# A change to a kernel

A Trainium2 kernel in Tile for eight cores. Each change is traced through the code before it is run; then its result is given, and at the end why.

## The inputs

From the reference program:

~~~python
kernel_name = 'mk_xattn_ffn_d1_seqx_r8_928edb'
~~~

The reference program's inputs, by name, type and shape, before any split over the cores:

~~~text
x: bfloat16 [4, 256, 512]
ctx_4096: bfloat16 [4, 1601, 512]
L0_xattn_Wq: bfloat16 [512, 512]
L0_xattn_Wk: bfloat16 [512, 128]
L0_xattn_Wv: bfloat16 [512, 128]
L0_xattn_Wo: bfloat16 [512, 512]
L0_ffn_gate_w: bfloat16 [16, 512]
L0_ffn_u: bfloat16 [896, 512]
L0_ffn_g: bfloat16 [896, 512]
L0_ffn_d: bfloat16 [512, 896]
~~~

## The kernel

This version passes the check below.

~~~python
import numpy as np
import ml_dtypes
from contextlib import ExitStack
from concourse import mybir
BF = mybir.dt.bfloat16
F32 = mybir.dt.float32
I32 = mybir.dt.int32
ACT = mybir.ActivationFunctionType
ALU = mybir.AluOpType
AX = mybir.AxisListType
NK = 1601
NT = 13
NQ = 64
NCH = 2
def input_shard_spec():
    return {
        "x": (("core_a", "core_b"), "hbm", None),
        "ctx_4096": (("core_a", "core_b"), None, None),
    }
def kernel(tc, ins, outs):
    nc = tc.nc
    x = ins["x"][0]
    ctx = ins["ctx_4096"][0]
    Wq, Wk, Wv, Wo = (ins["L0_xattn_" + n] for n in ("Wq", "Wk", "Wv", "Wo"))
    gw, uw, gg, dw = (ins["L0_ffn_" + n] for n in ("gate_w", "u", "g", "d"))
    out = outs[0]
    ev = np.arange(128)
    mask_np = np.stack([((ev // 16) % n == j) * 0.25 for n in (2, 4) for j in range(n)], 1).astype(np.float32)
    sel_np = np.zeros((16, 896), np.float32)
    for e in range(16):
        sel_np[e, e * 56:(e + 1) * 56] = 0.25
    bf = ml_dtypes.bfloat16
    mask_d = nc.inline_tensor(mask_np, name="c_mask")
    ident_d = nc.inline_tensor(np.eye(128, dtype=np.float32).astype(bf), name="c_ident")
    identf_d = nc.inline_tensor(np.concatenate(
        [np.eye(128, dtype=np.float32)], 1), name="c_identf")
    sel_d = nc.inline_tensor(sel_np.astype(bf), name="c_sel")
    PE, ACTE, DVE = mybir.EngineType.PE, mybir.EngineType.Activation, mybir.EngineType.DVE
    with ExitStack() as es:
        cp = es.enter_context(tc.sbuf_pool(name="const", bufs=1))
        wp = es.enter_context(tc.sbuf_pool(name="work", bufs=2))
        ep = es.enter_context(tc.sbuf_pool(name="expp", bufs=4))
        pv = es.enter_context(tc.psum_pool(name="ppv", bufs=1))
        pm = es.enter_context(tc.psum_pool(name="pmi", bufs=2))
        es2 = es.enter_context(ExitStack())
        es3 = es.enter_context(ExitStack())
        ps = es2.enter_context(tc.psum_pool(name="psc", bufs=1))
        x_s = cp.tile([128, 512], BF, name="x_s")
        x_h = cp.tile([128, NCH, 256], BF, name="x_h")
        ctxT = cp.tile([128, 4, 1664], BF, name="ctxT")
        wq_s = cp.tile([128, 4, 512], BF, name="wq_s")
        wqp = cp.tile([128, 4, 4, 8, 16], BF, name="wqp")
        wk_s = cp.tile([128, 4, 128], BF, name="wk_s")
        wv_s = cp.tile([128, 4, 128], BF, name="wv_s")
        wo_s = cp.tile([128, 2, 4, 512], BF, name="wo_s")
        gT = cp.tile([128, 4, 896], BF, name="gT")
        uT = cp.tile([128, 4, 896], BF, name="uT")
        dT = cp.tile([128, 7, 512], BF, name="dT")
        gwT = cp.tile([128, 4, 16], BF, name="gwT")
        mask = cp.tile([128, 6], F32, name="mask")
        ident = cp.tile([128, 128], BF, name="ident")
        identf = cp.tile([128, 128], F32, name="identf")
        sel = cp.tile([16, 896], BF, name="sel")
        kT = cp.tile([128, NT * 128], BF, name="kT")
        vx = cp.tile([128, NT, 8, 32], BF, name="vx")
        RATE, CAP = 1100, 100
        qz = {(ch, n): cp.tile([128, n, 4, NQ], BF, name=f"qz{ch}{n}") for ch, n in ((0, 2), (1, 2), (1, 4))}
        xn = cp.tile([128, 512], BF, name="xn")
        flags = cp.tile([128, NCH, 16], BF, name="flags")
        flags_all = cp.tile([128, 8, NCH * 16], BF, name="flags_all")
        bad = cp.tile([1, 1], I32, name="bad")
        ones = cp.tile([128, 128], BF, name="ones")
        res_s = [[cp.tile([128, 256], BF, name=f"res{c}{h}") for h in range(2)] for c in range(NCH)]
        every_s = [[cp.tile([64, 8, 256], BF, name=f"every{c}{h}") for h in range(2)] for c in range(NCH)]
        every_all = [e[:] for pair in every_s for e in pair]
        xnT = cp.tile([128, 4, 128], BF, name="xnT")
        es.enter_context(tc.manual_schedule(engines={PE, ACTE, DVE, mybir.EngineType.Pool, mybir.EngineType.SP}))
        CUT = ((0, 256), (256, 640), (640, 1152), (1152, 1600))
        nc.sync.dma_start(out=x_s[:], in_=x)
        nc.scalar.dma_start(out=wq_s[:], in_=Wq.rearrange("(c p) n -> p c n", p=128))
        nc.sync.dma_start_transpose(out=ctxT[:, :, 0:256], in_=ctx[0:256, :])
        nc.scalar.dma_start(out=wk_s[:], in_=Wk.rearrange("(c p) n -> p c n", p=128))
        nc.scalar.preload_act_table(ACT.Sqrt)
        nc.sync.dma_start(out=wv_s[:], in_=Wv.rearrange("(c p) n -> p c n", p=128))
        nc.gpsimd.dma_start(out=ident[:], in_=ident_d[:, :])
        nc.gpsimd.dma_start(out=mask[:], in_=mask_d[:, :])
        for a, b in CUT[1:]:
            nc.sync.dma_start_transpose(out=ctxT[:, :, a:b], in_=ctx[a:b, :])
        at_s = [cp.tile([128, 16, 32], BF, name=f"at{c}") for c in range(NCH)]
        warm = cp.tile([128, 512], BF, name="warm")
        nc.vector.memset(warm[:], 0.0)
        eps = cp.tile([128, 1], F32, name="eps")
        nc.vector.memset(eps[:], 1e-5)
        nc.gpsimd.memset(ones[:], 1.0)
        nc.gpsimd.memset(vx[:, :, :, 16:32], 1.0)
        nc.gpsimd.memset(kT[:, NK:], 0.0)
        nc.gpsimd.memset(vx[:, NT - 1], 0.0)
        nc.gpsimd.memset(vx[0:NK - (NT - 1) * 128, NT - 1, :, 16:32], 1.0)
        nc.sync.dma_start_transpose(out=gwT[:], in_=gw[:, :])
        nc.sync.dma_start_transpose(out=gT[:], in_=gg[:, :])
        nc.sync.dma_start_transpose(out=uT[:], in_=uw[:, :])
        nc.sync.dma_start_transpose(out=dT[:], in_=dw[:, :])
        cols = [0]
        pe = {"t": 0.0, "mode": None}
        act_t = [0.0]
        def cost(lhsT, out, conc):
            n, m = 1, 1
            for d in out.shape[1:]:
                n *= d
            for d in lhsT.shape[1:]:
                m *= d
            up = lambda v: 32 if v <= 32 else 64 if v <= 64 else 128
            mode = (up(lhsT.shape[0]), up(m))
            cols[0] += n * mode[0] * mode[1] // 16384
            pe["t"] += (0.109 if mode != pe["mode"] else 0.0) + max(n / 1950, 0.033) / conc
            pe["mode"] = mode
        def mm(out, lhsT, rhs, conc=1, **kw):
            cost(lhsT, out, conc)
            nc.tensor.matmul(out, lhsT, rhs, **kw)
        def tr(out, in_, idt):
            cost(in_, out, 0.5 if out.dtype == F32 else 1)
            nc.tensor.transpose(out, in_, idt)
        def clock():
            return pe["t"]
        def rsqrt(y, nv):
            a = wp.tile([128, 1], F32, name="ln_a")
            nc.vector.tensor_scalar(out=y.bitcast(I32), in0=nv.bitcast(I32), scalar1=-0.5,
                                    scalar2=float(0x5F3759DF - (1 << 22) - (1 << 30)), op0=ALU.mult, op1=ALU.add)
            for _ in range(2):
                nc.vector.scalar_tensor_tensor(out=a[:], in0=y, scalar=nv, in1=y, op0=ALU.mult, op1=ALU.mult)
                nc.vector.scalar_tensor_tensor(out=y, in0=a[:], scalar=1.5, in1=y, op0=ALU.add, op1=ALU.mult)
        def qproj(ch):
            qp = pm.tile([128, 512], F32, name="misc")
            for r in range(4):
                for c in range(4):
                    mm(qp[:, r * NQ:(r + 1) * NQ], wqp[:, c, r].rearrange("p g d -> p (g d)"),
                                     xnT[:, c, ch * NQ:(ch + 1) * NQ],
                                     start=(r == 0 and c == 0), stop=(c == 3), skip_group_check=True)
            for n in (2, 4)[:ch + 1]:
                nc.vector.tensor_tensor(
                    out=qz[ch, n][:].rearrange("p j r q -> p j (r q)"),
                    in0=qp[:, 0:256].rearrange("p (o f) -> p o f", o=1).to_broadcast([128, n, 256]),
                    in1=mask[:, n - 2:2 * n - 2].rearrange("p (j o) -> p j o", o=1).to_broadcast([128, n, 256]),
                    op=ALU.mult)
        def kproj(pool, name, a, b, eng):
            kp = pool.tile([128, 512], F32, name=name)
            for c in range(4):
                mm(kp[:, 0:b - a], wk_s[:, c, :], ctxT[:, c, a:b], start=(c == 0), stop=(c == 3))
            eng(kT[:, a:b], kp[:, 0:b - a])
        def vproj(pool, name, t0, t1):
            vp = pool.tile([128, 512], F32, name=name)
            n = min(128, NK - t0 * 128)
            for t in range(t0, t1):
                o = (t - t0) * 128
                for c in range(4):
                    mm(vp[0:n, o:o + 128], ctxT[:, c, t * 128:t * 128 + n], wv_s[:, c, :],
                                     start=(t == t0 and c == 0), stop=(c == 3), skip_group_check=True)
            nc.vector.tensor_copy(vx[0:n, t0:t1, :, 0:16],
                                  vp[0:n, 0:(t1 - t0) * 128].rearrange("p (t g d) -> p t g d", t=t1 - t0, g=8))
        wt_ = ps.tile([128, 1024], F32, name="sc2")
        for _ in range(8):
            mm(wt_[:, 0:512], warm[:, 0:128], warm[:], start=True, stop=True)
        st = wp.tile([128, 6], F32, name="ln_st")
        mv = wp.tile([128, 2], F32, name="ln_mv")
        hv = wp.tile([128, 1], F32, name="ln_v")
        y = wp.tile([128, 1], F32, name="ln_y")
        nc.vector.bn_stats(out=st[:], in_=x_s[:])
        nc.vector.bn_aggr(out=mv[:], in_=st[:])
        nc.scalar.activation(y[:], mv[:, 1:2], ACT.Sqrt, bias=eps[:])
        nc.scalar.preload_act_table(ACT.Exp)
        nc.vector.reciprocal(y[:], y[:])
        nc.vector.tensor_scalar(out=xn[:], in0=x_s[:], scalar1=mv[:, 0:1], scalar2=y[:], op0=ALU.subtract,
                                op1=ALU.mult)
        for c in range(4):
            src = wq_s[:, c, :].rearrange("p (g r d) -> p r g d", g=8, r=4)
            (nc.gpsimd if c == 3 else nc.vector).tensor_copy(wqp[:, c], src)
        with nc.allow_non_contiguous_dma(reason="one key"):
            nc.gpsimd.dma_start(out=ctxT[:, :, 1600:1601], in_=ctx[1600:1601, :].rearrange("o (c p) -> p c o", p=128))
        for h in range(2):
            nc.gpsimd.dma_start(out=x_h[h * 64:(h + 1) * 64],
                                in_=x[:, h * 256:(h + 1) * 256].rearrange("(c q) n -> q c n", q=NQ))
        nc.gpsimd.dma_start(out=identf[:], in_=identf_d[:, :])
        nc.gpsimd.dma_start(out=sel[:], in_=sel_d[:, :])
        nc.gpsimd.memset(wo_s[:], 0.0)
        for a_ in at_s:
            nc.gpsimd.memset(a_[:], 0.0)
        for b in range(2):
            for g in range(4):
                nc.gpsimd.dma_start(
                    out=wo_s[g * 32:g * 32 + 16, b],
                    in_=Wo[(b * 4 + g) * 64:(b * 4 + g + 1) * 64, :].rearrange("(r d) n -> d r n", d=16),
                )
        tp = ps.tile([128, 1536], F32, name="sc3")
        tpb = tp[:, 0:256].bitcast(BF)
        for c in range(4):
            tr(tpb[:, c * 128:(c + 1) * 128], xn[:, c * 128:(c + 1) * 128], ident[:])
        nc.vector.tensor_copy(xnT[:].rearrange("p c q -> p (c q)"), tpb)
        qproj(0)
        kproj(pv, "acc", 0, 256, nc.scalar.copy)
        def bg0():
            kproj(pm, "misc", 256, 640, nc.vector.tensor_copy)
            yield
            vproj(pm, "misc", 0, 2)
            yield
            for k, v in ((None, 2), (None, 3), (None, 4), ((640, 896), None), (None, 5), ((896, 1152), None),
                         (None, 6), (None, 7), (None, 8), ((1152, 1408), None), (None, 9), ((1408, NK), None),
                         (None, 10), (None, 11), (None, 12)):
                if k:
                    kproj(pm, "misc", k[0], k[1], nc.vector.tensor_copy)
                else:
                    vproj(pm, "misc", v, v + 1)
                yield
            qproj(1)
            yield
        es_cc = ExitStack()
        def count_flags(fp):
            mm(fp[0:1, 256:512], ones[:, 0:1], flags_all[:].rearrange("p r k -> p (r k)"), start=True, stop=True,
               skip_group_check=True)
            tot = wp.tile([1, 1], F32, name="tot")
            nc.vector.tensor_reduce(out=tot[:], in_=fp[0:1, 256:512], axis=AX.X, op=ALU.add)
            nc.vector.tensor_scalar(out=bad[:], in0=tot[:], scalar1=float(128 * 8 * NCH * 16), scalar2=None,
                                    op0=ALU.not_equal)
        def send_flags(cc, sem):
            inc = cc.remote_dma_broadcast_einops(flags_all[:], flags[:].rearrange("p c k -> p (c k)"), remote_sem=sem,
                                                 repeat="R p f -> S p R f")
            cc.wait_inc(sem, inc, acquire=[flags_all[:]])
        def send(cc, sems, ch):
            for h in range(2):
                inc = cc.remote_dma_broadcast_einops(every_s[ch][h][:], res_s[ch][h][h * 64:h * 64 + 64, :],
                                                     remote_sem=sems[h], repeat="R p f -> S p R f")
                cc.wait_inc(sems[h], inc, acquire=[every_s[ch][h][:]])
        def store(ch, eng):
            ov = out.rearrange("b (h c q) n -> c q (b h) n", h=2, c=NCH)[ch]
            nc.sync.dma_start(out=ov[:, :, 0:256], in_=every_s[ch][0][:])
            eng.dma_start(out=ov[:, :, 256:512], in_=every_s[ch][1][:])
        late_phase = []
        def tail(ch, acc, final, check=True, other=()):
            def run(mark):
                for v in other:
                    if v == mark:
                        break
            nbank = []
            def heat(b, n):
                for _ in range(n):
                    mm(b[:, 0:512], warm[:, 0:128], warm[:], start=True, stop=True)
            def bank(keep=True):
                if not final or not keep:
                    return pm.tile([128, 512], F32, name="misc")
                if not nbank:
                    es2.close()
                    nbank.append(es3.enter_context(tc.psum_pool(name="pfin", bufs=1)))
                nbank.append(nbank[0].tile([128, 512], F32, name=f"fin{len(nbank)}"))
                return nbank[-1]
            copy2 = nc.scalar.copy if final else nc.vector.tensor_copy
            a1 = wp.tile([128, 16, 32], F32, name="a1")
            rd = wp.tile([128, 16, 1], F32, name="rd")
            aT = wp.tile([128, 16, 32], BF, name="aT")
            at = at_s[ch]
            HB = [slice(0, 8), slice(8, 16)]
            flat = lambda v: v.rearrange("p k d -> p (k d)")
            for b, k in enumerate(HB):
                nc.vector.transpose(flat(a1[:, k]), acc[:, b * 256:(b + 1) * 256])
            for k in HB:
                nc.vector.reciprocal(rd[:, k], a1[:, k, 16:17])
            xp = None
            fl = wp.tile([128, 16, 1], F32, name="fl")
            def check_sums():
                if check:
                    den = a1[:, :, 16:17]
                    nc.vector.tensor_scalar(out=fl[:], in0=den, scalar1=1e-20, scalar2=None, op0=ALU.is_ge)
                    nc.vector.scalar_tensor_tensor(out=flags[:, ch].rearrange("p (k o) -> p k o", o=1), in0=den,
                                                   scalar=1e30, in1=fl[:], op0=ALU.is_le, op1=ALU.mult)
            if final:
                xq, xp = bank(), bank()
                mm(xp[:, 0:256], ident[:], x_h[:, ch, :], start=True, stop=False, skip_group_check=True)
            for k in HB:
                nc.vector.tensor_tensor(out=at[:, k, 0:16], in0=a1[:, k, 0:16], in1=rd[:, k].to_broadcast([128, 8, 16]),
                                        op=ALU.mult)
            for k in HB:
                nc.vector.transpose(flat(aT[:, k]), flat(at[:, k]))
            check_sums()
            yield 2.2
            if final:
                late_phase.append(1)
                nc.scalar.preload_act_table(ACT.Silu)
                run("down")
                nc.scalar.preload_act_table(ACT.Sqrt)
                heat(xq, 3)
                cc = es_cc.enter_context(tc.collective(replica_groups=[list(range(8))], sems=5,
                                                    shared_outs=[flags_all[:]] + every_all))
                send_flags(cc, cc.sems[0])
            if not final:
                xp = bank()
                mm(xp[:, 0:256], ident[:], x_h[:, ch, :], start=True, stop=False, skip_group_check=True)
            for b in range(2):
                for r in range(4):
                    k = b * 8 + r * 2
                    for h in range(2):
                        mm(xp[h * 64:h * 64 + 64, 0:256], aT[:, k:k + 2].rearrange("p k d -> p (k d)"),
                           wo_s[:, b, r, h * 256:(h + 1) * 256], start=False, stop=(b == 1 and r == 3),
                           conc=2, skip_group_check=True)
                    yield 0
            x1 = xp[:, 0:256]
            st = wp.tile([128, 6], F32, name="ln_st")
            mv = wp.tile([128, 2], F32, name="ln_mv")
            hv = wp.tile([128, 1], F32, name="ln_v")
            y = wp.tile([128, 1], F32, name="ln_y")
            nc.vector.bn_stats(out=st[:], in_=x1)
            nc.vector.bn_aggr(out=mv[:], in_=st[:])
            nc.vector.scalar_tensor_tensor(out=mv[:, 1:2], in0=mv[:, 0:1], scalar=mv[:, 0:1], in1=mv[:, 1:2],
                                           op0=ALU.mult, op1=ALU.add)
            ms = wp.tile([128, 2], F32, name="ms")
            m2 = wp.tile([128, 2], F32, name="m2")
            for h in range(2):
                o_, i_ = slice(h * 64, h * 64 + 64), slice(64 - h * 64, 128 - h * 64)
                nc.vector.tensor_scalar(out=ms[o_, 0:1], in0=mv[i_, 0:1], scalar1=0.5, scalar2=None, op0=ALU.mult)
                nc.vector.tensor_scalar(out=ms[o_, 1:2], in0=mv[i_, 1:2], scalar1=0.5, scalar2=1e-5, op0=ALU.mult,
                                        op1=ALU.add)
            nc.vector.scalar_tensor_tensor(out=m2[:], in0=mv[:], scalar=0.5, in1=ms[:], op0=ALU.mult, op1=ALU.add)
            nc.vector.scalar_tensor_tensor(out=hv[:], in0=m2[:, 0:1], scalar=m2[:, 0:1], in1=m2[:, 1:2],
                                           op0=ALU.mult, op1=ALU.subtract)
            if final:
                nc.scalar.activation(y[:], hv[:], ACT.Sqrt, scale=-2.0)
                nc.scalar.preload_act_table(ACT.Silu)
                nc.vector.reciprocal(y[:], y[:])
            else:
                rsqrt(y[:], hv[:])
            x2f = wp.tile([128, 256], F32, name="x2f")
            for c in range(2):
                cs = slice(c * 128, (c + 1) * 128)
                nc.vector.tensor_scalar(out=x2f[:, cs], in0=x1[:, cs], scalar1=m2[:, 0:1], scalar2=y[:],
                                        op0=ALU.subtract, op1=ALU.mult)
            if final:
                run(None)
                send(cc, cc.sems[3:5], 0)
                store(0, nc.sync)
                heat(xq, 7)
            else:
                x1t = wp.tile([128, 256], F32, name="x1")
                nc.vector.tensor_copy(x1t[:], x1)
                x1 = x1t[:]
            yield 3.4
            x2T = wp.tile([128, 2, 2, 64], BF, name="x2T")
            x2lT = wp.tile([128, 2, 2, 64], BF, name="x2lT")
            tp = xq if final else bank()
            for c in range(2):
                tr(tp[:, c * 128:(c + 1) * 128], x2f[:, c * 128:(c + 1) * 128], identf[:, 0:128])
            v2, v2l = (w[:].rearrange("p c h q -> p (c h q)") for w in (x2T, x2lT))
            R2 = 2.0 ** 0.5
            if final:
                nc.scalar.mul(v2, tp[:, 0:256], R2)
            else:
                nc.vector.tensor_scalar(out=v2, in0=tp[:, 0:256], scalar1=R2, scalar2=None, op0=ALU.mult)
            nc.vector.scalar_tensor_tensor(out=v2l, in0=tp[:, 0:256], scalar=R2, in1=v2, op0=ALU.mult,
                                           op1=ALU.subtract)
            CH = [(0, 0), (0, 1), (1, 0), (1, 1)]
            yield 0.6
            def gu1(b, o, wt, m, fst):
                for k, (c, h) in enumerate(CH):
                    mm(b[:, o:o + 64], wt[:, h * 2 + c, m * 128:(m + 1) * 128], x2T[:, c, h, :],
                       start=fst and k == 0, stop=(k == 3), skip_group_check=True)
            def gu(b, o, wt, m0, m1, fst):
                for m in range(m0, m1):
                    gu1(b, o + (m - m0) * 64, wt, m, fst and m == m0)
            parts = ((0, 2), (2, 4), (4, 7))
            done = []
            def ffn(m0, m1):
                n = (m1 - m0) * 64
                b = bank()
                done.append((m0, m1, b[:, 0:n], b[:, n:2 * n]))
                for k, wt in enumerate((gT, uT)):
                    for m in range(m0, m1):
                        gu1(b, k * n + (m - m0) * 64, wt, m, k == 0 and m == m0)
                        yield 0
            lp = bank()
            if not final:
                first = ffn(*parts[0])
                next(first)
                yield 0
                next(first)
                yield 0
            if final:
                b1, b2 = bank(), bank()
            for j, w in enumerate((x2T, x2lT)):
                for k, (c, h) in enumerate(CH):
                    mm(lp[0:64, 0:16], w[:, c, h, :], gwT[:, h * 2 + c, :], start=(j == 0 and k == 0),
                       stop=(j == 1 and k == 3), skip_group_check=True)
                if final:
                    gu(b1, j * 192, gT, j * 3, 3 + j, j == 0)
            lg = wp.tile([64, 16], F32, name="lg")[:]
            m8 = wp.tile([64, 8], F32, name="m8")
            nm = wp.tile([64, 1], F32, name="nm")
            tt = wp.tile([64, 16], F32, name="tt")
            mk = wp.tile([64, 16], F32, name="mk")
            wb = wp.tile([64, 16], BF, name="wb")
            if final:
                lg = lp[0:64, 0:16]
            else:
                nc.vector.tensor_copy(lg, lp[0:64, 0:16])
            nc.vector.max(out=m8[:], in_=lg)
            nc.vector.tensor_scalar(out=nm[:], in0=m8[:, 0:1], scalar1=m8[:, 1:2], scalar2=-0.5, op0=ALU.add,
                                    op1=ALU.mult)
            nc.vector.tensor_scalar(out=mk[:], in0=lg, scalar1=m8[:, 1:2], scalar2=None, op0=ALU.is_ge)
            def gatew(wtp):
                wtb = wtp[0:16, 64:96].bitcast(BF)
                tr(wtb, wb[:], ident[0:64, 0:64])
                wT = wp.tile([16, 64], BF, name="wT")
                if final:
                    nc.scalar.mul(wT[:], wtb, 2.0)
                else:
                    copy2(wT[:], wtb)
                return wT
            wB = wp.tile([128, 448], BF, name="wB")
            def gateb(wT):
                wbp = bank(False)
                for m in range(7):
                    mm(wbp[:, m * 64:(m + 1) * 64], sel[:, m * 128:(m + 1) * 128], wT[:],
                                     start=(m == 0), stop=True, skip_group_check=True)
                if final:
                    return wbp
                nc.vector.tensor_copy(wB[:, 0:128], wbp[:, 0:128])
                nc.vector.tensor_copy(wB[:, 128:448], wbp[:, 128:448])
                return wB
            def gate():
                nc.scalar.activation(tt[:], lg, ACT.Tanh, bias=nm[:])
                act_t[0] += 0.2
                nc.vector.scalar_tensor_tensor(out=wb[:], in0=tt[:], scalar=1.0, in1=mk[:], op0=ALU.add, op1=ALU.mult)
            hT = wp.tile([128, 7, 64], BF, name="hT")
            halves = ((0, 4), (4, 7))
            if final:
                gate()
                gu(b2, 256, gT, 4, 7, True)
                gu(b2, 0, uT, 0, 4, False)
                gu(b1, 256, uT, 4, 7, False)
                wT = gatew(lp)
                wB = gateb(wT)
                heat(xq, 2)
                gub = [(b1[:, 0:256], b2[:, 0:256]), (b2[:, 256:448], b1[:, 256:448])]
            th_ = {}
            def act_late(m0, m1, g_, u_):
                n = (m1 - m0) * 64
                sg = wp.tile([128, 256], F32, name="sg")
                us = wp.tile([128, 256], F32, name="us")
                nc.scalar.activation(sg[:, 0:n], g_, ACT.Silu)
                nc.scalar.mul(us[:, 0:n], u_, 2.0)
                nc.gpsimd.tensor_tensor(out=us[:, 0:n], in0=us[:, 0:n], in1=wB[:, m0 * 64:m1 * 64], op=ALU.mult)
                nc.gpsimd.tensor_tensor(out=hT[:, m0:m1].rearrange("p m q -> p (m q)"), in0=sg[:, 0:n],
                                        in1=us[:, 0:n], op=ALU.mult)
            def act1(m0, m1, g_, u_):
                n = (m1 - m0) * 64
                th = th_[m0] = wp.tile([128, 256], F32, name="th")
                if final:
                    nc.scalar.activation(th[:, 0:n], g_, ACT.Silu)
                else:
                    nc.scalar.activation(th[:, 0:n], g_, ACT.Tanh, scale=0.5)
                    act_t[0] += 0.047 + n / 1200
                    nc.vector.scalar_tensor_tensor(out=th[:, 0:n], in0=th[:, 0:n], scalar=1.0, in1=g_,
                                                   op0=ALU.add, op1=ALU.mult)
            def act2(m0, m1, g_, u_):
                n = (m1 - m0) * 64
                th = th_[m0]
                uw_ = wp.tile([128, 256], F32, name="uw")
                hm = hT[:, m0:m1].rearrange("p m q -> p (m q)")
                wm = wB[:, m0 * 64:m1 * 64]
                if final:
                    nc.vector.tensor_tensor(out=uw_[:, 0:n], in0=th[:, 0:n], in1=u_, op=ALU.mult)
                    nc.vector.tensor_tensor(out=hm, in0=uw_[:, 0:n], in1=wm, op=ALU.mult)
                else:
                    nc.vector.tensor_tensor(out=uw_[:, 0:n], in0=u_, in1=wm, op=ALU.mult)
                    nc.vector.tensor_tensor(out=hm, in0=th[:, 0:n], in1=uw_[:, 0:n], op=ALU.mult)
            if final:
                for (m0, m1), (g_, u_) in zip(halves, gub):
                    act1(m0, m1, g_, u_)
                    act2(m0, m1, g_, u_)
                dp = xp[:, 0:256]
            else:
                yield 0
                tl = clock()
                for _ in first:
                    yield 0
                yield max(0.75 - (clock() - tl), 0)
                gate()
                yield 0.35
                wT = gatew(lp)
                act1(*done[0])
                yield 0.3
                gateb(wT)
                act2(*done[0])
                yield 0.85
                for p_ in parts[1:]:
                    yield from ffn(*p_)
                    if late_phase:
                        act_late(*done[-1])
                    else:
                        act1(*done[-1])
                        act2(*done[-1])
                    yield 0
                yield 0.9
                yield "down"
                dp = bank()[:, 0:256]
            for m in range(7):
                if not final and m:
                    yield 0
                for h in range(2):
                    mm(dp[h * 64:h * 64 + 64, :], hT[:, m, :], dT[:, m, h * 256:(h + 1) * 256],
                                     start=(m == 0 and not final), stop=(m == 6), conc=2, skip_group_check=True)
            if final:
                nc.vector.tensor_copy(res_s[ch][0][0:64, :], dp[0:64, :])
                nc.scalar.copy(res_s[ch][1][64:128, :], dp[64:128, :])
                send(cc, cc.sems[1:3], ch)
                es_cc.close()
                count_flags(lp)
                store(ch, nc.scalar)
            else:
                for h in range(2):
                    p = slice(h * 64, h * 64 + 64)
                    nc.vector.tensor_tensor(out=res_s[ch][h][p, :], in0=dp[p, :], in1=x1[p, :], op=ALU.add)
            yield 0
        banks = [(ch, t, s) for ch in range(NCH) for t in range(NT) for s in range(4)]
        groups = []
        while banks:
            n = 2 if len(groups) % 2 else 3
            groups.append(banks[:n])
            banks = banks[n:]
        def scores(i, fill=0):
            grp = groups[i]
            n = 2 if i % 2 else 3
            sc = ps.tile([128, n * 512], F32, name=f"sc{n}")
            if fill > 0:
                mm(sc[:, 0:fill], warm[:, 0:128], warm[:, 0:fill], start=True, stop=True)
            for k, (ch, t, s) in enumerate(grp):
                n = 4 if ch == 1 and i % 2 and grp[0][2] % 2 else 2
                j = 2 * s % n
                p = slice((2 * s - j) * 16, (2 * s - j + n) * 16)
                mm(sc[:, k * 512:(k + 1) * 512], kT[p, t * 128:(t + 1) * 128],
                                 qz[ch, n][p, j:j + 2].rearrange("p j r q -> p (j r q)"), start=True, stop=True,
                   conc=len(grp))
            return sc
        accs = [None, None]
        def values(ch, t, s, ex, n=128):
            if accs[ch] is None:
                accs[ch] = pv.tile([128, 512], F32, name="acc")
            for j in range(2):
                g = 2 * s + j
                p = (g % 4) * 32
                mm(accs[ch][p:p + 32, (g // 4) * 256:(g // 4 + 1) * 256], vx[0:n, t, g, :],
                                 ex[:, j * 256:j * 256 + 256],
                                 start=(t == 0 and g < 4), stop=(t == NT - 1), conc=3, skip_group_check=True)
        bg = bg0()
        pend = [scores(0), scores(1)]
        next(bg)
        late = []
        swapped = hold = False
        ready = 0.0
        debt, t0 = -CAP, clock()
        span = lambda j: 0.047 + 0.428 * len(groups[j]) if j < len(groups) else 0.0
        landed = [clock()] * 2
        act_t[0] = clock()
        for i, grp in enumerate(groups):
            sc = pend.pop(0)
            w = len(grp) * 512
            ex = ep.tile([128, 1536], BF, name="ex")
            nc.scalar.activation(ex[:, 0:w], sc[:, 0:w], ACT.Exp)
            act_t[0] = max(act_t[0], landed[i]) + span(i)
            pe["t"] = max(pe["t"], act_t[0] + 0.065)
            if i + 2 < len(groups):
                pend.append(scores(i + 2, 512 if hold and i > 2 else 256 if i + 3 < len(groups) and groups[i + 2][0][0] != groups[i + 1][0][0] else 0))
                landed.append(pe["t"] + 0.19)
            if i == 0:
                next(bg)
            for v in late:
                values(*v)
            hold = bool(late)
            late = []
            swap = False
            for k, (ch, t, s) in enumerate(grp):
                v = (ch, t, s, ex[:, k * 512:(k + 1) * 512])
                if i == 0 or ch == 1 and grp[0][0] == 0:
                    late.append(v)
                else:
                    values(*v)
                swap = swap or (ch == 0 and t == NT - 1 and s == 3)
            if swap:
                for _ in bg:
                    pass
                bg = tail(0, accs[0], False)
                swapped = True
            due = act_t[0] + span(i + 1) + span(i + 2) - 0.19 - (0.263 + 0.109) - 0.1
            if swapped:
                while clock() >= ready and clock() + 0.15 <= due:
                    lat = next(bg, None)
                    if lat is None:
                        break
                    if lat == "down":
                        break
                    ready = clock() + lat if lat else ready
            else:
                next(bg, None)
            debt = max(debt + RATE * (clock() - t0) - cols[0], -CAP)
            cols[0], t0 = 0, clock()
            fill = int(min(debt, 1024, (due - clock() - 0.109) * 1950)) // 32 * 32
            hold = hold or late or swap
            if fill >= 64 and i + 2 < len(groups) and not hold:
                for n in (min(fill, 512), fill - 512):
                    if n > 0:
                        mm(accs[-1 if accs[1] else 0][:, 0:n], warm[:, 0:128], warm[:, 0:n], start=False, stop=False,
                           skip_group_check=True)
        for _ in tail(1, accs[1], True, other=bg):
            pass
        def slow(big):
            late_phase.clear()
            mx = wp.tile([128, 32], F32, name="mx")
            nmx = wp.tile([128, 2, 32], BF, name="nmx")
            mT = wp.tile([64, 128], BF, name="mT")
            dl = wp.tile([64, 32], BF, name="dl")
            md = cp.tile([64, 32, 64], BF, name="md")
            for h in range(32):
                g, r = divmod(h, 4)
                p = slice(g // 2 * 32, g // 2 * 32 + 32)
                row = big.tile([128, 2048], F32, name="row")
                for ch in range(NCH):
                    for o in range(0, NK, 512):
                        n = min(512, NK - o)
                        nc.tensor.matmul(row[ch * 64:ch * 64 + 64, o:o + n], qz[ch, 2][p, g % 2, r, :], kT[p, o:o + n],
                                         start=True, stop=True, skip_group_check=True)
                nc.vector.tensor_reduce(out=mx[:, h:h + 1], in_=row[:, 0:NK], axis=AX.X, op=ALU.max)
            nc.vector.tensor_scalar(out=nmx[:, 0], in0=mx[:], scalar1=-1.0, scalar2=None, op0=ALU.mult)
            nc.vector.scalar_tensor_tensor(out=nmx[:, 1], in0=mx[:], scalar=-1.0, in1=nmx[:, 0], op0=ALU.mult,
                                           op1=ALU.subtract)
            mp = pm.tile([128, 512], F32, name="misc")[0:64, 0:64].bitcast(BF)
            nc.tensor.transpose(mp, nmx[:].rearrange("p a h -> p (a h)"), ident[:])
            nc.vector.tensor_copy(mT[:], mp)
            nc.vector.tensor_tensor(out=dl[:], in0=ident[0:64, 0:32], in1=ident[0:64, 32:64], op=ALU.add)
            for ch in range(NCH):
                nc.vector.tensor_tensor(
                    out=md[:],
                    in0=mT[:, ch * 64:ch * 64 + 64].rearrange("p (o q) -> p o q", o=1).to_broadcast([64, 32, 64]),
                    in1=dl[:].rearrange("p (h o) -> p h o", o=1).to_broadcast([64, 32, 64]), op=ALU.mult)
                mdf = md[:].rearrange("p h q -> p (h q)")
                accs[ch] = None
                for t in range(NT):
                    n = min(128, NK - t * 128)
                    sc = big.tile([128, 2048], F32, name="row")
                    for s in range(4):
                        p = slice(s * 32, s * 32 + 32)
                        so = sc[0:n, s * 512:(s + 1) * 512]
                        nc.tensor.matmul(so, ones[0:64, 0:n], mdf[:, s * 512:(s + 1) * 512], start=True, stop=False,
                                         skip_group_check=True)
                        nc.tensor.matmul(so, kT[p, t * 128:t * 128 + n],
                                         qz[ch, 2][p, 0:2].rearrange("p j r q -> p (j r q)"), start=False, stop=True,
                                         skip_group_check=True)
                    ex = cp.tile([128, 2048], BF, name="ex_s")
                    nc.scalar.activation(ex[0:n, :], sc[0:n, :], ACT.Exp)
                    for s in range(4):
                        values(ch, t, s, ex[0:n, s * 512:(s + 1) * 512], n)
                for _ in tail(ch, accs[ch], False, False):
                    pass
                with tc.collective(replica_groups=[list(range(8))], shared_outs=[e[:] for e in every_s[ch]],
                                   sems=2) as cc:
                    send(cc, cc.sems, ch)
                store(ch, nc.sync)
        es3.close()
        flag = nc.values_load(bad[0:1, 0:1], min_val=0, max_val=1)
        with tc.If(flag != 0):
            with tc.psum_pool(name="pslow", bufs=1) as big:
                slow(big)
~~~

## The check

Each version is built for the chip and then run in the instruction-level simulator with its race detector on. The run must end, and the outputs must be finite and agree with the reference within bounds. A version can fail by a data race, a semaphore race, a deadlock, NaN or inf, wrong values, a read of memory that it has not written, or a refusal by the build. The simulator fills memory that was never written with NaN and refuses most reads of bytes that still belong to an earlier tile. Tile gives a tile its slot at its first write; tiles of one tag take their slots in the order in which the code first writes them, while other ready work may be reordered; a deadlock over slots is found when the kernel is built. The race detector takes semaphore waits and drains, with what follows from them, as order. Queue order serves between TensorE's matmuls and transposes, except in the row-tile case below; on another engine it does not order a compute instruction's write after an earlier compute instruction's read, whatever the distance. It also counts as data races, when nothing orders them, two engines on one PSUM bank and 32-partition quadrant, reads included; two matmuls from different row tiles of one tiling mode into one bank and quadrant; and two Pool instructions in which different Q7 cores both read or both write the same 16 partitions, the cores being counted from each operand's start partition. A wait on an engine's compute instruction covers its earlier compute instructions. Most reads of SBUF or PSUM bytes last written under another tensor's name are refused, padding included.

## Change 1, to the kernel above

~~~diff
--- before.py
+++ after.py
@@ -10,6 +10,8 @@
 AX = mybir.AxisListType
 NK = 1601
 NT = 13
+NF = 12
+PK, LK = 4, 6
 NQ = 64
 NCH = 2
 def input_shard_spec():
@@ -25,7 +27,7 @@
     gw, uw, gg, dw = (ins["L0_ffn_" + n] for n in ("gate_w", "u", "g", "d"))
     out = outs[0]
     ev = np.arange(128)
-    mask_np = np.stack([((ev // 16) % n == j) * 0.25 for n in (2, 4) for j in range(n)], 1).astype(np.float32)
+    mask_np = np.stack([((ev // 16) % n == j) * (1.0 if n == 8 else 0.25) for n in (2, 4, 8) for j in range(n)], 1).astype(np.float32)
     sel_np = np.zeros((16, 896), np.float32)
     for e in range(16):
         sel_np[e, e * 56:(e + 1) * 56] = 0.25
@@ -57,7 +59,11 @@
         uT = cp.tile([128, 4, 896], BF, name="uT")
         dT = cp.tile([128, 7, 512], BF, name="dT")
         gwT = cp.tile([128, 4, 16], BF, name="gwT")
-        mask = cp.tile([128, 6], F32, name="mask")
+        mask = cp.tile([128, 14], F32, name="mask")
+        kz = cp.tile([128, 128], BF, name="kz")
+        c8 = cp.tile([128, 4, 8], BF, name="c8")
+        vr = cp.tile([8, 8, 32], BF, name="vr")
+        vL = cp.tile([8, 8, 32], BF, name="vL")
         ident = cp.tile([128, 128], BF, name="ident")
         identf = cp.tile([128, 128], F32, name="identf")
         sel = cp.tile([16, 896], BF, name="sel")
@@ -94,8 +100,8 @@
         nc.gpsimd.memset(ones[:], 1.0)
         nc.gpsimd.memset(vx[:, :, :, 16:32], 1.0)
         nc.gpsimd.memset(kT[:, NK:], 0.0)
-        nc.gpsimd.memset(vx[:, NT - 1], 0.0)
-        nc.gpsimd.memset(vx[0:NK - (NT - 1) * 128, NT - 1, :, 16:32], 1.0)
+        nc.gpsimd.memset(kz[:], 0.0)
+        nc.gpsimd.memset(vr[:, :, 16:32], 1.0)
         nc.sync.dma_start_transpose(out=gwT[:], in_=gw[:, :])
         nc.sync.dma_start_transpose(out=gT[:], in_=gg[:, :])
         nc.sync.dma_start_transpose(out=uT[:], in_=uw[:, :])
@@ -197,6 +203,22 @@
         nc.vector.tensor_copy(xnT[:].rearrange("p c q -> p (c q)"), tpb)
         qproj(0)
         kproj(pv, "acc", 0, 256, nc.scalar.copy)
+        def vlast():
+            a = NF * 128
+            nc.vector.tensor_copy(c8[:], ctxT[:, :, NK - 1:NK].to_broadcast([128, 4, 8]))
+            nc.vector.tensor_tensor(out=kz[:, 0:8], in0=mask[:, 6:14], in1=kT[:, NK - 1:NK].to_broadcast([128, 8]),
+                                    op=ALU.mult)
+            vp = pm.tile([128, 512], F32, name="misc")
+            for c in range(4):
+                for j in range(2):
+                    mm(vp[j * 64:j * 64 + 64, 0:128], ctxT[:, c, a:a + 64], wv_s[:, c, :], conc=2,
+                       start=(c == 0), stop=(c == 3), skip_group_check=True)
+            for c in range(4):
+                mm(vp[0:8, 128:256], c8[:, c, :], wv_s[:, c, :], start=False, stop=(c == 3), skip_group_check=True)
+            nc.vector.tensor_copy(vx[:, NF, :, 0:16], vp[:, 0:128].rearrange("p (g d) -> p g d", g=8))
+            nc.vector.tensor_copy(vr[:, :, 0:16], vp[0:8, 128:256].rearrange("p (g d) -> p g d", g=8))
+            nc.vector.tensor_tensor(out=vL[:], in0=vr[:], op=ALU.mult,
+                                    in1=ident[0:8, 0:8].rearrange("p (g o) -> p g o", o=1).to_broadcast([8, 8, 32]))
         def bg0():
             kproj(pm, "misc", 256, 640, nc.vector.tensor_copy)
             yield
@@ -208,7 +230,7 @@
                 if k:
                     kproj(pm, "misc", k[0], k[1], nc.vector.tensor_copy)
                 else:
-                    vproj(pm, "misc", v, v + 1)
+                    vproj(pm, "misc", v, v + 1) if v < NF else vlast()
                 yield
             qproj(1)
             yield
@@ -505,8 +527,8 @@
                     mm(dp[h * 64:h * 64 + 64, :], hT[:, m, :], dT[:, m, h * 256:(h + 1) * 256],
                                      start=(m == 0 and not final), stop=(m == 6), conc=2, skip_group_check=True)
             if final:
-                nc.vector.tensor_copy(res_s[ch][0][0:64, :], dp[0:64, :])
-                nc.scalar.copy(res_s[ch][1][64:128, :], dp[64:128, :])
+                nc.scalar.copy(res_s[ch][0][0:64, :], dp[0:64, :])
+                nc.vector.tensor_copy(res_s[ch][1][64:128, :], dp[64:128, :])
                 send(cc, cc.sems[1:3], ch)
                 es_cc.close()
                 count_flags(lp)
@@ -516,12 +538,18 @@
                     p = slice(h * 64, h * 64 + 64)
                     nc.vector.tensor_tensor(out=res_s[ch][h][p, :], in0=dp[p, :], in1=x1[p, :], op=ALU.add)
             yield 0
-        banks = [(ch, t, s) for ch in range(NCH) for t in range(NT) for s in range(4)]
+        banks = []
+        for ch in range(NCH):
+            banks += [(ch, t, s) for t in range(NF) for s in range(4)] + [(ch, NF, s) for s in (PK, PK + 1, LK)]
         groups = []
         while banks:
             n = 2 if len(groups) % 2 else 3
-            groups.append(banks[:n])
+            groups.append(sorted(banks[:n], key=lambda v: v[2] == LK))
             banks = banks[n:]
+        def width(grp):
+            return len(grp) * 512 - (256 if grp[-1][2] == LK else 0)
+        def mixed(grp):
+            return grp[0][0] != grp[-1][0]
         def scores(i, fill=0):
             grp = groups[i]
             n = 2 if i % 2 else 3
@@ -529,23 +557,47 @@
             if fill > 0:
                 mm(sc[:, 0:fill], warm[:, 0:128], warm[:, 0:fill], start=True, stop=True)
             for k, (ch, t, s) in enumerate(grp):
+                o = k * 512
+                q2 = qz[ch, 2][:].rearrange("p j r q -> p j (r q)")
+                if s == LK:
+                    for j in range(2):
+                        mm(sc[:, o:o + 256], kz[:], q2[:, j], start=(j == 0), stop=(j == 1), skip_group_check=True)
+                    continue
+                if s >= PK:
+                    for u in range(2):
+                        p = slice((2 * (s - PK) + u) * 32, (2 * (s - PK) + u) * 32 + 32)
+                        for j in range(2):
+                            mm(sc[j * 64:j * 64 + 64, o + u * 256:o + u * 256 + 256], kT[p, t * 128:t * 128 + 64],
+                               q2[p, j], conc=2, start=(u == 0), stop=True, skip_group_check=True)
+                    continue
                 n = 4 if ch == 1 and i % 2 and grp[0][2] % 2 else 2
                 j = 2 * s % n
                 p = slice((2 * s - j) * 16, (2 * s - j + n) * 16)
-                mm(sc[:, k * 512:(k + 1) * 512], kT[p, t * 128:(t + 1) * 128],
-                                 qz[ch, n][p, j:j + 2].rearrange("p j r q -> p (j r q)"), start=True, stop=True,
-                   conc=len(grp))
+                mm(sc[:, o:o + 512], kT[p, t * 128:(t + 1) * 128],
+                   qz[ch, n][p, j:j + 2].rearrange("p j r q -> p (j r q)"), start=True, stop=True, conc=len(grp))
             return sc
         accs = [None, None]
+        def pvmm(ch, g, v, ex, start=False):
+            p = (g % 4) * 32
+            mm(accs[ch][p:p + 32, (g // 4) * 256:(g // 4 + 1) * 256], v, ex, start=start, stop=False, conc=3,
+               skip_group_check=True)
         def values(ch, t, s, ex, n=128):
             if accs[ch] is None:
                 accs[ch] = pv.tile([128, 512], F32, name="acc")
-            for j in range(2):
-                g = 2 * s + j
-                p = (g % 4) * 32
-                mm(accs[ch][p:p + 32, (g // 4) * 256:(g // 4 + 1) * 256], vx[0:n, t, g, :],
-                                 ex[:, j * 256:j * 256 + 256],
-                                 start=(t == 0 and g < 4), stop=(t == NT - 1), conc=3, skip_group_check=True)
+            if s == LK:
+                for b in range(2):
+                    mm(accs[ch][:, b * 256:b * 256 + 256], vL[:, b * 4:b * 4 + 4, :].rearrange("p g d -> p (g d)"),
+                       ex[0:8, 0:256], start=False, stop=True, skip_group_check=True)
+                return
+            for u in range(2 if s >= PK else 1):
+                for j in range(2):
+                    if s >= PK:
+                        p = slice(j * 64, j * 64 + 64)
+                        g = 2 * (2 * (s - PK) + u) + j
+                        pvmm(ch, g, vx[p, t, g, :], ex[p, u * 256:u * 256 + 256])
+                    else:
+                        g = 2 * s + j
+                        pvmm(ch, g, vx[:, t, g, :], ex[:, j * 256:j * 256 + 256], t == 0 and g < 4)
         bg = bg0()
         pend = [scores(0), scores(1)]
         next(bg)
@@ -553,18 +605,18 @@
         swapped = hold = False
         ready = 0.0
         debt, t0 = -CAP, clock()
-        span = lambda j: 0.047 + 0.428 * len(groups[j]) if j < len(groups) else 0.0
+        span = lambda j: 0.047 + width(groups[j]) / 1200 if j < len(groups) else 0.0
         landed = [clock()] * 2
         act_t[0] = clock()
         for i, grp in enumerate(groups):
             sc = pend.pop(0)
-            w = len(grp) * 512
+            w = width(grp)
             ex = ep.tile([128, 1536], BF, name="ex")
             nc.scalar.activation(ex[:, 0:w], sc[:, 0:w], ACT.Exp)
             act_t[0] = max(act_t[0], landed[i]) + span(i)
             pe["t"] = max(pe["t"], act_t[0] + 0.065)
             if i + 2 < len(groups):
-                pend.append(scores(i + 2, 512 if hold and i > 2 else 256 if i + 3 < len(groups) and groups[i + 2][0][0] != groups[i + 1][0][0] else 0))
+                pend.append(scores(i + 2, 512 if hold and i > 2 else 256 if i + 3 < len(groups) and mixed(groups[i + 2]) else 0))
                 landed.append(pe["t"] + 0.19)
             if i == 0:
                 next(bg)
@@ -575,11 +627,11 @@
             swap = False
             for k, (ch, t, s) in enumerate(grp):
                 v = (ch, t, s, ex[:, k * 512:(k + 1) * 512])
-                if i == 0 or ch == 1 and grp[0][0] == 0:
+                if i == 0 or ch == 1 and mixed(grp):
                     late.append(v)
                 else:
                     values(*v)
-                swap = swap or (ch == 0 and t == NT - 1 and s == 3)
+                swap = swap or (ch == 0 and s == LK)
             if swap:
                 for _ in bg:
                     pass
@@ -637,22 +689,24 @@
                     in0=mT[:, ch * 64:ch * 64 + 64].rearrange("p (o q) -> p o q", o=1).to_broadcast([64, 32, 64]),
                     in1=dl[:].rearrange("p (h o) -> p h o", o=1).to_broadcast([64, 32, 64]), op=ALU.mult)
                 mdf = md[:].rearrange("p h q -> p (h q)")
-                accs[ch] = None
-                for t in range(NT):
-                    n = min(128, NK - t * 128)
+                accs[ch] = pv.tile([128, 512], F32, name="acc")
+                for t in range(NT + 1):
+                    n = 128 if t < NF else 64 if t == NF else 1
+                    ko = t * 128 if t <= NF else NK - 1
                     sc = big.tile([128, 2048], F32, name="row")
                     for s in range(4):
                         p = slice(s * 32, s * 32 + 32)
                         so = sc[0:n, s * 512:(s + 1) * 512]
                         nc.tensor.matmul(so, ones[0:64, 0:n], mdf[:, s * 512:(s + 1) * 512], start=True, stop=False,
                                          skip_group_check=True)
-                        nc.tensor.matmul(so, kT[p, t * 128:t * 128 + n],
+                        nc.tensor.matmul(so, kT[p, ko:ko + n],
                                          qz[ch, 2][p, 0:2].rearrange("p j r q -> p (j r q)"), start=False, stop=True,
                                          skip_group_check=True)
                     ex = cp.tile([128, 2048], BF, name="ex_s")
                     nc.scalar.activation(ex[0:n, :], sc[0:n, :], ACT.Exp)
-                    for s in range(4):
-                        values(ch, t, s, ex[0:n, s * 512:(s + 1) * 512], n)
+                    for g in range(8):
+                        pvmm(ch, g, vx[0:n, t, g, :] if t <= NF else vr[0:1, g, :], ex[0:n, g * 256:(g + 1) * 256],
+                             t == 0 and g < 4)
                 for _ in tail(ch, accs[ch], False, False):
                     pass
                 with tc.collective(replica_groups=[list(range(8))], shared_outs=[e[:] for e in every_s[ch]],
~~~

### Trace

1. Hunks in order.
 - Constants `NF = 12`, `PK, LK = 4, 6`.
 - `mask_np` and `mask` grow from 6 to 14 columns. New tiles are `kz`, `c8`, `vr`, `vL`.
 - The two `vx[..., NT - 1]` memsets go. Memsets of `kz` and `vr[:, :, 16:32]` come.
 - `vlast()` writes `c8`, `kz`, one `misc` bank, `vx[:, NF]`, `vr` and `vL`. `bg0` calls it for v = 12.
 - The two final copies of `dp` swap engines.
 - `banks` has 51 entries per chunk. `sorted`, `width` and `mixed` are new.
 - `scores` gets LK and PK branches into `sc2`/`sc3` banks. `values` gets the same, into `acc`.
 - The loop uses `width` and `mixed`, and swap fires on LK.
 - `slow` runs 14 key blocks through `pvmm`.

2. Mask and space. Columns 6:14 are (ev//16)%8 == j with value 1.0, so column g selects the 16 partitions of head g. `mask[:, n - 2:2 * n - 2]` still gives 0:2 and 2:6. SBUF growth per partition is 32 + 256 + 64 + 512 + 512 bytes, which is small.

3. Does anything read `vx[:, 12]` unwritten? Columns 16:32 come from the whole-tile memset to 1.0. Columns 0:16 come from `nc.vector.tensor_copy(vx[:, NF, :, 0:16], vp[:, 0:128]...)` on all 128 partitions. `vp` is written on 0:64 and 64:128, each with keys 1536..1599, so both halves hold the same 64 keys. `vr` has 16:32 from Pool and 0:16 from VectorE. `vL` is written whole. Every byte has a writer.

4. Written-bits in `vlast`. The c = 0 matmuls with start clear the bank in quadrants 0-1 (j = 0) and 2-3 (j = 1), then set columns 0:128. `vp[0:8, 128:256]` starts with start=False: its bits are clear, so c = 0 overwrites and c = 1..3 add. All of these contract over 128 rows, so there is a single row tile. The PSUM operands of the copies are single inputs. This part is right.

5. When does `vlast` come relative to its readers? Generator steps: one before the loop, two at i = 0, then one per i, so step k+3 falls at i = k. `kproj(1408, NK)` is step 14 (i = 11). `vlast` is step 17 (i = 14). `qproj(1)` is step 18 (i = 15). Chunk 0 has 51 banks and groups alternate 3, 2: group 19 = banks 48, 49 = (0,12,4),(0,12,5), and its scores are issued at i = 17. Group 20 = (0,12,6),(1,0,0),(1,0,1), sorted with LK last, issued at i = 18. All sources are traced earlier, `kz[:, 0:8]` included. `kz` reads `kT[:, 1600]`, already written at i = 11.

6. Widths and the last group. Group 20: 3·512 − 256 = 1280 columns, LK occupying 1024:1280, all written. Group 40 = (1,12,5),(1,12,6): 768 columns. Group 39 = (1,11,3),(1,12,4): 1024 columns, and PK writes 0:64 and 64:128 for both 256-column halves. Exp reads no unwritten column. `mixed` holds for group 20, so its chunk-1 banks go late while LK goes straight to `accs[0]`, before swap.

7. LK mathematics. `kz` column g holds k of head g. The sum over j of `q2[:, j]` restores the full q·0.25, so row g gives head g's score. Rows 8..127 score 0 and are not used: `ex[0:8, 0:256]`. `vL` row g is nonzero only in block g. `vL[:, b*4:b*4+4]` gives 128 output partitions, four heads by 32, matching acc's (g%4)*32 and bank half b. Correct.

8. PK values. `p = slice(j * 64, ...)` gives row tiles 0 and 64, in a 64-row mode. Does one quadrant of acc see both? g = 2·(2(s−4)+u)+j, so j = 0 gives g%4 in {0, 2} and j = 1 gives {1, 3}. Even quadrants are written only from row tile 0 and odd quadrants only from row tile 64. The two sets are disjoint, so no row-tile conflict arises inside PK. The neighbours in acc use 128 rows (full array) or 8 rows (32-row mode), hence other tiling modes.

9. PK scores, same question. Group 19, k = 0, s = 4, o = 0:
 - u = 0: p = 0:32. j = 0 writes `sc[0:64, 0:256]`, j = 1 writes `sc[64:128, 0:256]`.
 - u = 1: p = 32:64. j = 0 writes `sc[0:64, 256:512]`, j = 1 writes `sc[64:128, 256:512]`.
 The lhsT is `kT[p, t * 128:t * 128 + 64]`, 32 rows by 64 columns each time, so all four share one mode. u picks row tile 0 or 32, and j picks column tile 0 or 64. Columns 0:512 fp32 from o = 0 are exactly one 2 KiB bank. So u0/j0 (row tile 0) and u1/j0 (row tile 32) both write this bank in quadrants 0 and 1. The j = 1 pair does the same in quadrants 2 and 3.

10. Does anything order the pair? They sit on the TensorE queue with only u0/j1 between them. Queue order does not serve across two row tiles of one tiling mode in one bank and quadrant. The Trainium skill's PSUM page says different row tiles may not access one bank at once and that software must synchronise them, a violation raising a collision error or giving wrong sums. Tile gives two TensorE instructions queue order only, and no drain or separate PSUM tile stands here. The disjoint columns 0:256 and 256:512 do not help, since the unit is bank × quadrant.

11. Do the old scores have this shape? There, each bank gets one matmul from one row tile, `sc[:, o:o + 512]`, and neighbouring row tiles go to neighbouring banks. The PK branch is the first place where two row tiles of one tiling mode share a bank of one score tile. It recurs for s = 5 (rows 64 and 96), and in chunk 1 in groups 39 and 40.

12. Remaining places. The swapped final copies: ScalarE reads `dp[0:64]` and VectorE `dp[64:128]`, in different quadrants, with `res_s` written and sent under the same names. In `slow`, blocks 0..11 use 128 keys, block 12 uses 64 and block 13 uses key 1600 with `vr[0:1, g, :]`. The sums are complete. Each `so` has its own bank, with a 64-row then a 32-row matmul, in different modes.

13. Weighing. Slots, shapes, initialised bytes and arithmetic hold. The pair in step 9 is on the main path of every run, with nothing ordering it, at group 19's scores. The forecast is a data race on a PSUM bank between matmuls of row tiles 0 and 32, met before any value could be compared.

Verdict before the run: it fails with a data race (chance of passing: 6 in 100).

### Result

The version failed with a data race.

~~~text
concourse.bass_interp.WorkerRaceCondition: Worker process crashed during simulation: 1 (exit code 1), 2 (exit code 1), 3 (exit code 1), 4 (exit code 1), 5 (exit code 1), 6 (exit code 1), 7 (exit code 1), 8 (exit code 1)
Worker 1 raised bass_rust.PsumBankConflict: PSUM bank conflict (core 0): PE WRITE(sc2_575) and the earlier PE WRITE(sc2_575) both use PSUM bank 3, partitions 0-31, and nothing orders them: the earlier instruction is PE instruction #526 and engine PE is only synchronized with PE instructions through #466. PSUM collision: two Tensor Engine matmuls from different row tiles (stationary operands at SBUF partitions 0 and 32, tiling mode 32x64) write the same PSUM bank quadrant (partitions 0-63 and 0-63) without ordering. The PE array runs different row tiles of one tiling mode concurrently; on trn2  [cut]
Prior Instruction I-576 :  PE Matmult wait:S[Activation_88]>=20 out=[dt.float32@sc2_575_set:[[1024, 64], [1, 256]]] in=[dt.bfloat16@qz02_134_set:[[512, 32], [1, 256]], dt.bfloat16@kT_132_set+1536:[[1664, 32], [1, 64]]] start_tensor_calc=True stop_tensor_calc=True tile_size=(32, 64) tile_position=(0, 0) ldweights=False  layer=timed_kernel
Current Instruction I-578 :  PE Matmult out=[dt.float32@sc2_575_set+256:[[1024, 64], [1, 256]]] in=[dt.bfloat16@qz02_134_set+16384:[[512, 32], [1, 256]], dt.bfloat16@kT_132_set+54784:[[1664, 32], [1, 64]]] start_tensor_calc=False stop_tensor_calc=True tile_size=(32, 64) tile_position=(32, 0) ldweights=False  layer=timed_kernel
Prior Instruction Traceback:
File "kernel.py", line 619, in kernel
pend.append(scores(i + 2, 512 if hold and i > 2 else 256 if i + 3 < len(groups) and mixed(groups[i + 2]) else 0))
File "kernel.py", line 570, in scores
mm(sc[j * 64:j * 64 + 64, o + u * 256:o + u * 256 + 256], kT[p, t * 128:t * 128 + 64],
~~~

## Trying a fix

Step 9 found it: I-576 and I-578 are its u0/j0 and u1/j0 pair, row tiles 0 and 32 of mode 32x64, in bank 3. A repair must give each PK bank one row tile; 64-row operands with the four-head mask do so, and chunk 0 needs that mask too.

~~~diff
--- before.py
+++ after.py
@@ -71,5 +71,5 @@
         vx = cp.tile([128, NT, 8, 32], BF, name="vx")
         RATE, CAP = 1100, 100
-        qz = {(ch, n): cp.tile([128, n, 4, NQ], BF, name=f"qz{ch}{n}") for ch, n in ((0, 2), (1, 2), (1, 4))}
+        qz = {(ch, n): cp.tile([128, n, 4, NQ], BF, name=f"qz{ch}{n}") for ch, n in ((0, 2), (0, 4), (1, 2), (1, 4))}
         xn = cp.tile([128, 512], BF, name="xn")
         flags = cp.tile([128, NCH, 16], BF, name="flags")
@@ -143,5 +143,5 @@
                                      xnT[:, c, ch * NQ:(ch + 1) * NQ],
                                      start=(r == 0 and c == 0), stop=(c == 3), skip_group_check=True)
-            for n in (2, 4)[:ch + 1]:
+            for n in (2, 4):
                 nc.vector.tensor_tensor(
                     out=qz[ch, n][:].rearrange("p j r q -> p j (r q)"),
@@ -566,8 +566,9 @@
                 if s >= PK:
                     for u in range(2):
-                        p = slice((2 * (s - PK) + u) * 32, (2 * (s - PK) + u) * 32 + 32)
+                        p = slice((s - PK) * 64, (s - PK) * 64 + 64)
                         for j in range(2):
                             mm(sc[j * 64:j * 64 + 64, o + u * 256:o + u * 256 + 256], kT[p, t * 128:t * 128 + 64],
-                               q2[p, j], conc=2, start=(u == 0), stop=True, skip_group_check=True)
+                               qz[ch, 4][p, 2 * u + j].rearrange("p r q -> p (r q)"), conc=2, start=(u == 0),
+                               stop=True, skip_group_check=True)
                     continue
                 n = 4 if ch == 1 and i % 2 and grp[0][2] % 2 else 2
~~~

All four matmuls of a PK bank now share one row tile, 0 for s = 4 and 64 for s = 5. Mask column 2 * u + j keeps exactly the head that `values` reads. The new `qz[0, 4]` costs 2048 bytes per partition, which fits. The remaining risk is a second fault behind the first: the PK writes into `acc` from row tiles 0 and 64, the `vL` path, or the build of `slow`. Step 8 argues that the quadrants stay disjoint. Chance of passing: 80 in 100.

The patched version passed the check.

The run bears out the cause: with one row tile per PK bank the race is gone, and the values agree. That a repair must do this was too strong, since a wait that orders the two row tiles would also remove the race. The patched version was not run on a chip. The patch cures the fault without adding a wait, and its lines also mend s = 5 and groups 39 and 40. It gives up the 32-row operands and adds a masked copy on VectorE in `qproj(0)`. Whether the check entered `slow` is not shown.

## Why change 1 failed

The deciding rule is in the message and on the Trainium skill's PSUM page: queue order does not separate two row tiles of one tiling mode in one bank and quadrant. Before the change, each score bank took one score matmul from one row tile. A warm matmul from `fill` may precede it, but that one has 128 rows and so another tiling mode. So no pair arose within one score tile.

A chip would meet this fault: the page reports error 1004 at four or more fp32 columns per matmul, and here there are 256.

The trace in hindsight. The forecast before the first run was right, and steps 9 and 10 decided it. Step 11 says that each old score bank gets one matmul. It leaves out the warm matmul that `fill` can put first into a group's first bank, which does not change its conclusion. The group contents, widths, generator trips and byte growth recount as written. The repeats named in step 11 (s = 5, groups 39 and 40) are not run in the failing version. The patched version keeps the PK values of step 8, `vlast`, the LK path and the swapped copies, so the doubts closed on them hold for the check; whether the check entered `slow` is not shown.

To carry over. When a change puts several matmuls into one PSUM bank, list for each the start partition of the stationary operand, the tiling mode, and the output's bank and quadrants. Two different row tiles of one mode in the same bank and quadrant, with nothing ordering them, are a fault, even on disjoint columns.
